# A change to a kernel

A Trainium2 kernel in raw Bass. Each change is traced through the code before it is run; then its result is given, and at the end why.

## The inputs

From the reference program:

~~~python
kernel_name = 'mk_vit_tower_d2_tok_img768_r4_787efd'
~~~

The reference program's inputs, by name, type and shape:

~~~text
x: float32 [64, 64, 64, 3]
L0_tok_W: float32 [768, 192]
L0_tok_b: float32 [192]
L0_tok_pos_emb: float32 [16, 192]
L0_attn_W_qkv: float32 [192, 576]
L0_attn_b_qkv: float32 [576]
L0_ffn_phi: float32 [4, 256, 192]
L0_ffn_w1: float32 [4, 192, 768]
L0_ffn_b1: float32 [4, 768]
L0_ffn_w2: float32 [4, 768, 192]
L0_ffn_b2: float32 [4, 192]
L1_attn_qA: float32 [192, 48]
L1_attn_qB: float32 [48, 192]
L1_attn_kA: float32 [192, 48]
L1_attn_kB: float32 [48, 192]
L1_attn_vA: float32 [192, 48]
L1_attn_vB: float32 [48, 192]
L1_attn_o_w: float32 [192, 192]
L1_ffn_Wg: float32 [192, 4]
L1_ffn_bg: float32 [4]
L1_ffn_Wge: float32 [4, 192, 8]
L1_ffn_bge: float32 [4, 8]
L1_ffn_W1: float32 [32, 192, 768]
L1_ffn_b1: float32 [32, 768]
L1_ffn_W2: float32 [32, 768, 192]
L1_ffn_b2: float32 [32, 192]
~~~

## The kernel

This version passes the check below. Parts that the changes do not touch are left out, as marked.

~~~python
import numpy as np
import concourse.bass as bass
from concourse import mybir
from contextlib import ExitStack
F32 = mybir.dt.float32
BF16 = mybir.dt.bfloat16
U32 = mybir.dt.uint32
I32 = mybir.dt.int32
ACT = mybir.ActivationFunctionType
ALU = mybir.AluOpType
AX = mybir.AxisListType
P = 128
IMAGES, PATCHES, D = 64, 16, 192
TOKENS = IMAGES * PATCHES
TILES = TOKENS // P
TILE_IMAGES = P // PATCHES
KD, NKD = 96, 2
PATCH_CHUNKS = 768 // P
EPS = 1e-5
BIG = float(2.0 ** 100)
SLOT_E, SLOTS, HID = 4, 256, 768
ALL_SLOTS = SLOT_E * SLOTS
SLOT_CHUNKS = ALL_SLOTS // P
HC = HID // P
HALF = HID // 2
# ... lines 26 to 31 stand in the diff
MOE_TILES = (TOPK * TOKENS + EXPERTS * (P - 1)) // P
LANE_BITS = 7
class Chain:
    def __init__(self, eng, sem, base=0, turn=None):
        self.eng, self.sem, self.base, self.n, self.turn = eng, sem, base, 0, turn
    def after(self, ins):
        self.n += 1
        ins.then_inc(self.sem, 1)
        self.eng.wait_ge(self.sem, self.base + self.n)
        if self.turn is not None:
            self.eng.sem_inc(self.turn, 1)
class Scope(ExitStack):
    ended = []
    def __init__(self, nc, stage):
        super().__init__()
        self.nc, self.stage = nc, stage
    def sb(self, name, shape, dt=F32):
        return self.enter_context(self.nc.sbuf_tensor(f"{self.stage}_{name}", shape, dt))
    def ps(self, name, shape, dt=F32):
        return self.enter_context(self.nc.psum_tensor(f"{self.stage}_{name}", shape, dt))
    def sem(self, name):
        sem = self.nc.alloc_semaphore(f"{self.stage}_{name}")
        Scope.ended.append(sem)
        return sem
    @staticmethod
    def retire(nc):
        nc.clear_and_free_semaphores(Scope.ended)
        nc.all_engine_barrier()
        Scope.ended = []
    def block(self):
        return self.enter_context(self.nc.Block())
def keep_busy(pe, g, bank, products):
    for _ in range(products):
        pe.matmul(bank[:, 0:P], g.ident[:], g.ident[:], start=True, stop=True)
def embed(nc, g, xT, tokW, pos_rows, tok_b_rows):
    with Scope(nc, "emb") as s:
        x_sb = s.sb("x", [P, PATCH_CHUNKS, TOKENS])
        w_sb = s.sb("w", [P, PATCH_CHUNKS, D])
        pos = s.sb("pos", [P, D])
        tokb = s.sb("tokb", [P, D])
        acc = [s.ps(f"acc{i}", [P, 512]) for i in range(TILES)]
        w_in = [s.sem(f"w_in{j}") for j in range(PATCH_CHUNKS)]
        rows_in, bias_ready, acc_ready, h_done = (s.sem(n) for n in ("rows_in", "bias_ready", "acc_ready", "h_done"))
        block = s.block()
        @block.sync
        def _(sp):
            for j in range(PATCH_CHUNKS):
                sp.dma_start(w_sb[:, j, :], tokW[:, j, :]).then_inc(w_in[j], 16)
                sp.dma_start(x_sb[:, j, :], xT[:, j, :]).then_inc(w_in[j], 16)
            sp.dma_start(g.phi[:], g.d_phi).then_inc(g.phi_in, 16)
            sp.dma_start(g.w1[:], g.d_w1).then_inc(g.w1_in, 16)
            sp.dma_start(g.w2[:], g.d_w2).then_inc(g.w2_in, 16)
        @block.scalar
        def _(act):
            act.dma_start(g.ident[:], g.d_ident).then_inc(g.ident_in, 16)
            act.dma_start(pos[:], pos_rows).then_inc(rows_in, 16)
            act.dma_start(tokb[:], tok_b_rows).then_inc(rows_in, 16)
        @block.tensor
        def _(pe):
            pe.wait_ge(g.ident_in, 16)
            keep_busy(pe, g, acc[-1], 6)
            for j in range(PATCH_CHUNKS):
                pe.wait_ge(w_in[j], 32)
                for i in range(TILES):
                    mm = pe.matmul(acc[i][:, 0:D], x_sb[:, j, i * P:(i + 1) * P], w_sb[:, j, :],
                                   start=(j == 0), stop=(j == PATCH_CHUNKS - 1))
                    if j == PATCH_CHUNKS - 1:
                        mm.then_inc(acc_ready, 1)
        @block.vector
        def _(dve):
            dve.wait_ge(rows_in, 32)
            dve.tensor_tensor(pos[:], pos[:], tokb[:], ALU.add).then_inc(bias_ready, 1)
            dve.wait_ge(bias_ready, 1)
            for i in range(TILES):
                dve.wait_ge(acc_ready, i + 1)
                dve.tensor_tensor(g.h[:, i, :], acc[i][:, 0:D], pos[:], ALU.add).then_inc(h_done, 1)
            dve.wait_ge(h_done, TILES)
def layernorm(nc, g, stage, banks=None, loads=(), loaded=None):
    with Scope(nc, stage) as s:
# ... lines 111 to 114 left out
        stats_ready, mv_ready, step, var_ready, sd_ready, xn_ready, t_ready, xnT_done = (
# ... lines 116 to 142 left out
        def _(pe):
            pe.wait_ge(g.ident_in, 16)
            keep_busy(pe, g, psT[-1], 16)
            for i in range(TILES):
                pe.wait_ge(xn_ready, i + 1)
                for k in range(NKD):
                    at = (i % 2 * NKD + k) * P
                    tr = pe.transpose(psT[i // 2][0:KD, at:at + P], g.xn[:, i, k * KD:(k + 1) * KD], g.ident[:])
                tr.then_inc(t_ready, 1)
        @block.scalar
        def _(act):
            act.wait_ge(var_ready, 1)
            act.activation(sd[:], ve[:], ACT.Sqrt).then_inc(sd_ready, 1)
            for j in range(TILES // 2):
                act.wait_ge(t_ready, 2 * j + 2)
                for k in range(NKD):
                    src = psT[j][0:KD, :].rearrange("p (i k c) -> p i k c", i=2, k=NKD)[:, :, k, :]
                    dst = g.xnT[:, k, 2 * j * P:(2 * j + 2) * P].rearrange("p (i c) -> p i c", i=2)
                    act.activation(dst, src, ACT.Copy).then_inc(xnT_done, 1)
HEADS_U = 6
KEYS_DEEP = 3
class Attend:
# ... lines 165 to 181 left out
    def scores(self, pe, u, operands):
# ... lines 183 to 186 left out
        for b in range(2):
            q, k = operands(u, b)
            mm = pe.matmul(self.sc[u % 2][:, b, 0:3 * P], q, k, start=True, stop=True)
        mm.then_inc(self.sc_ready, 1)
    def transposes(self, pe, u):
# ... lines 192 to 194 left out
        for hd in range(HEADS_U):
            tr = pe.transpose(self.pt[hd // 4][:, (hd % 4) * P:(hd % 4 + 1) * P], self.prob[:, u % 2, hd, :], self.g.ident[:])
# ... lines 197 to 238 left out
def attention0(nc, g, a):
    DH, GH = 16, 6
# ... lines 241 to 248 left out
        w_in, qk_ready, qk_done, v_ready, v_done, step = (
            s.sem(n) for n in ("w_in", "qk_ready", "qk_done", "v_ready", "v_done", "step"))
# ... lines 251 to 332 left out
            def finish(u):
                i, grp = u // 2, u % 2
                hs = g.h[:, i, grp * 96:(grp + 1) * 96]
                dve.wait_ge(t.av_ready, u + 1)
                dve.tensor_tensor(o[:, u % 2, :].rearrange("p (h d) -> p h d", h=GH),
                                  t.av[u % 2][:, 0:GH * DH].rearrange("p (h d) -> p h d", h=GH),
                                  t.rinv[:, u % 2, :].unsqueeze(2).to_broadcast([P, GH, DH]), ALU.mult).then_inc(t.av_done, 1)
                dve.wait_ge(t.av_done, u + 1)
                c.after(dve.tensor_tensor(hs, hs, o[:, u % 2, :], ALU.add))
# ... lines 342 to 353 left out
def attention1(nc, g, a):
    DH, GH, RANK = 32, 3, 48
# ... lines 356 to 358 left out
    with Scope(nc, "at1") as s:
# ... lines 360 to 368 left out
        w_in, rot_ready, low_ready, low_done, qk_ready, cs_done, rope_done, v_ready, v_done, oT_ready, o_ready, prob_ready, step = (
            s.sem(n) for n in ("w_in", "rot_ready", "low_ready", "low_done", "qk_ready", "cs_done", "rope_done", "v_ready",
                               "v_done", "oT_ready", "o_ready", "prob_ready", "step"))
# ... lines 372 to 385 left out
        parts = [(x, grp, half) for x in range(2) for grp in range(2) for half in range(2)]
# ... lines 387 to 470 left out
        def _(dve):
            c = Chain(dve, step)
            dve.wait_ge(w_in, 16 * len(loads))
            for x in range(2):
                src = wb[:, x, :].rearrange("p (h r d) -> p h r d", h=HEADS_U, r=2)
                dst = wr[:, x, :].rearrange("p (h r d) -> p h r d", h=HEADS_U, r=2)
                dve.tensor_scalar(dst[:, :, 0, :], src[:, :, 1, :], -1.0, None, ALU.mult).then_inc(rot_ready, 1)
                dve.tensor_copy(dst[:, :, 1, :], src[:, :, 0, :]).then_inc(rot_ready, 1)
            for n, (x, grp, half) in enumerate(parts):
                dst = (t.qT[0:KD] if x == 0 else t.kT[:])[:, grp, half * 512:(half + 1) * 512]
# ... lines 481 to 487 left out
            def finish(u):
                dve.wait_ge(o_ready, u + 1)
                dve.tensor_tensor(g.h[:, u, :], g.h[:, u, :], t.av[u % 2][:, 256:256 + D], ALU.add).then_inc(t.av_done, 1)
# ... lines 491 to 509 left out
def slot_weights(nc, g, CT, Dn, zn):
    with Scope(nc, "slw") as s:
# ... lines 512 to 520 left out
            s.sem(n) for n in ("step", "cl_ready", "lg_ready", "cmax_ready", "cexp_ready", "rz_ready", "cw_ready", "tp_ready",
                               "ct_done", "dl_ready", "dsub_ready", "dexp_ready", "dsum_ready", "dn_done"))
        block = s.block()
        def chunks(bank):
# ... lines 525 to 532 left out
        def _(pe):
            pe.wait_ge(g.phi_in, 16)
            def transposed(bank, src, ready):
                for c in range(SLOT_CHUNKS):
                    tr = pe.transpose(chunks(bank)[:, c, :], src[:, c * P:(c + 1) * P], g.ident[:])
                tr.then_inc(ready, 1)
            def logits(i):
                if i >= 2:
                    pe.wait_ge(lg_ready, i - 1)
                for half in range(2):
                    for k in range(NKD):
                        mm = pe.matmul(cl[:, i % 2, half, :], g.xnT[:, k, i * P:(i + 1) * P],
# ... lines 545 to 548 left out
            for i in range(TILES + 1):
# ... lines 550 to 554 left out
                if i >= 1:
                    pe.wait_ge(cw_ready, i)
# ... lines 557 to 562 left out
        def _(act):
            def leave(i):
                act.wait_ge(cl_ready, i + 1)
                if i >= 2:
                    act.wait_ge(dl_ready, i - 1)
                    act.wait_ge(cmax_ready, i - 1)
                act.activation(lg[:, i % 2, :].rearrange("p (a c) -> p a c", a=2), cl[:, i % 2], ACT.Copy).then_inc(lg_ready, 1)
            leave(0)
            for i in range(TILES + 1):
# ... lines 572 to 581 left out
                if i < TILES:
                    act.wait_ge(rz_ready, i + 1)
                    act.activation(ex[:, b, :], ex[:, b, :], ACT.Copy, scale=rz[:, b:b + 1]).then_inc(cw_ready, 1)
                if i >= 1:
                    act.wait_ge(tp_ready, i)
                    act.activation(tile(CT, i - 1), chunks(tp), ACT.Copy).then_inc(ct_done, 1)
                if i < TILES:
                    act.wait_ge(dsub_ready, i + 1)
                    act.activation(tile(Dn, i), tile(Dn, i), ACT.Exp).then_inc(dexp_ready, 1)
        @block.vector
        def _(dve):
# ... lines 593 to 603 left out
            for i in range(TILES):
# ... lines 605 to 609 left out
                dve.wait_ge(cexp_ready, SLOT_E * (i + 1))
                c.after(dve.tensor_reduce(zsum[:, b:b + 1], ze[:, b, :], AX.X, ALU.add))
                dve.reciprocal(rz[:, b:b + 1], zsum[:, b:b + 1]).then_inc(rz_ready, 1)
                if i + 1 < TILES:
                    maximum(i + 1)
                dve.wait_ge(rz_ready, i + 1)
                c.after(dve.tensor_scalar(zn[:, i, :], ze[:, b, :], rz[:, b:b + 1], None, ALU.mult))
                if i >= 1:
                    sums(i - 1)
            sums(TILES - 1)
        @block.gpsimd
        def _(pool):
            for i in range(TILES):
# ... lines 623 to 633 stand in the diff
        b_in, step, g_ready, one, rest1, two, three, b_done, g_out = (
# ... lines 635 to 650 stand in the diff
        @block.tensor
        def _(pe):
            pe.wait_ge(g.w1_in, 16)
# ... lines 654 to 680 stand in the diff
        @block.vector
        def _(dve):
            c = Chain(dve, step)
            dve.wait_ge(b_in, 16)
            c.after(dve.tensor_copy(bp[:, 0, :], b1f[:, 0, :]))
            c.after(dve.tensor_tensor(b1f[:, 1, :], b1f[:, 0, :], bp[:, 0, :], ALU.subtract))
            c.after(dve.tensor_copy(bp[:, 1, :], b1f[:, 1, :]))
            dve.tensor_tensor(bp[:, 2, :], b1f[:, 1, :], bp[:, 1, :], ALU.subtract).then_inc(b_done, 1)
# ... lines 689 to 900 stand in the diff
                                                  zn[:, bass.ds(t, 1), e:e + 1].rearrange("p o e -> p (o e)"),
                                                  acc[:], ALU.mult, ALU.add)
# ... lines 903 to 940 stand in the diff
    SETS = TILES * G1 + TILES
    LOWEST = float(np.finfo(np.float32).min)
    with Scope(nc, "rte") as s:
        wg = s.sb("wg", [KD, NKD, G1 + EXPERTS])
        bg = s.sb("bg", [P, G1 + EXPERTS])
        tri, ones = s.sb("tri", [P, P]), s.sb("ones", [P, P])
        tri32 = s.sb("tri32", [P, EXPERTS, EXPERTS])
        steps = s.sb("steps", [P, TILES])
        lane, tile_lane = s.sb("lane", [P, P]), s.sb("tile_lane", [P, MOE_TILES])
# ... lines 950 to 965 left out
        part = s.sb("part", [P, 2, 2, TILES, G1])
# ... lines 967 to 972 left out
        cnt, need, base, incl = (s.sb(n, [P, EXPERTS]) for n in ("cnt", "need", "base", "incl"))
# ... lines 974 to 976 left out
        val_ready, mask_ready, tile_ready, row_in_ready = (s.sem(n) for n in ("val_ready", "mask_ready", "tile_ready", "row_in_ready"))
        quarter = TILES * TOPK // 4
        c_in, lg_ready, ones_ready, diff_ready, exp_ready, sel_ready, pos_ready, in_ready, step = (
            s.sem(n) for n in ("c_in", "lg_ready", "ones_ready", "diff_ready", "exp_ready", "sel_ready", "pos_ready",
                               "in_ready", "step"))
        xn_out, row_ready, owner_ready, owner_out, slot_done = (
            s.sem(n) for n in ("xn_out", "row_ready", "owner_ready", "owner_out", "slot_done"))
# ... lines 984 to 990 left out
        def _(sp):
            sp.dma_start(xn_dram.rearrange("(i p) d -> p i d", p=P), g.xn[:]).then_inc(xn_out, 16)
            sp.wait_ge(xn_out, 16)
# ... lines 994 to 1002 left out
        def _(pe):
            pe.wait_ge(c_in, 16 * len(loads))
            for i in range(TILES):
                for k in range(NKD):
                    mm = pe.matmul(ps_lg[:, i * 36:(i + 1) * 36], g.xnT[:, k, i * P:(i + 1) * P], wg[:, k, :],
                                   start=(k == 0), stop=(k == NKD - 1))
            mm.then_inc(lg_ready, 1)
# ... lines 1010 to 1013 left out
            pe.matmul(ps_cnt[:, 0:EXPERTS], ones[:], cum[:, TILES, :], start=True, stop=True).then_inc(pos_ready, 1)
            pe.wait_ge(owner_ready, 1)
            pe.matmul(ps_cnt[0:1, P:P + MOE_TILES], owner[:], g.ident[:, 0:MOE_TILES], start=True, stop=True).then_inc(owner_out, 1)
            for n in range(TILES * TOPK):
# ... lines 1018 to 1020 left out
                mm = pe.matmul(ps_row[:, 0:2 * MOE_TILES], in_lane[:, n, :], row_in[:, n].rearrange("p a t -> p (a t)"), start=(n == 0), stop=(n == TILES * TOPK - 1))
# ... lines 1022 to 1027 left out
        def _(dve):
# ... lines 1029 to 1098 left out
            for n in range(0, TILES * TOPK, quarter):
                at = slice(n, n + quarter)
# ... lines 1101 to 1114 left out
def expert_tiles(nc, g, a, rt, xn_dram, y_dram):
    DEEP = 3
    ROUNDS = MOE_TILES // DEEP
    with Scope(nc, "ext") as s:
        w1 = s.sb("w1", [KD + 1, DEEP, NKD, HID])
        w2 = s.sb("w2", [P, DEEP, HC, D])
        b2 = s.sb("b2", [P, DEEP, D])
        x = s.sb("x", [P, DEEP, D])
        xT = s.sb("xT", [KD + 1, DEEP, NKD, P])
        H = s.sb("H", [P, DEEP, HC, P])
        y = s.sb("y", [P, DEEP, D])
        xi, yi = ([s.sb(f"{n}{i}", [P, 1], U32) for i in range(DEEP)] for n in ("xi", "yi"))
        hp = [s.ps(f"hp{i}", [P, 2, 512]) for i in range(DEEP)]
        xp, yp = s.ps("xp", [P, 512]), s.ps("yp", [P, 512])
        xi_ready, yi_ready, xp_ready, xT_done, hid_ready, gelu_done, y_ready, y_done, consts, turn = (
            s.sem(n) for n in ("xi_ready", "yi_ready", "xp_ready", "xT_done", "hid_ready", "gelu_done", "y_ready",
                               "y_done", "consts", "turn"))
        w1_in, w2_in, x_in, y_out = ([s.sem(f"{n}{i}") for i in range(DEEP)] for n in ("w1_in", "w2_in", "x_in", "y_out"))
        block = s.block()
        def program(eng, tile):
            for p in range(DEEP):
                tile(p, p, 0, True, False)
            with eng.Fori(1, ROUNDS - 1) as r:
                for p in range(DEEP):
                    tile(DEEP * r + p, p, r, False, False)
            for p in range(DEEP):
                tile(DEEP * (ROUNDS - 1) + p, p, ROUNDS - 1, False, True)
# ... lines 1142 to 1155 left out
        def _(pe):
            pe.wait_ge(consts, 1)
            def transpose_x(t, p, r):
# ... lines 1159 to 1161 left out
                for k in range(NKD):
                    tr = pe.transpose(xp[0:KD, k * P:(k + 1) * P], x[:, p, k * KD:(k + 1) * KD], g.ident[:])
                tr.then_inc(xp_ready, 1)
            def up(t, p, r, first):
# ... lines 1166 to 1169 left out
                for c in range(HC):
                    for k in range(NKD):
                        rows = KD + k
                        mm = pe.matmul(hp[p][:, c // 3, (c % 3) * P:(c % 3 + 1) * P], w1[0:rows, p, k, c * P:(c + 1) * P],
                                       xT[0:rows, p, k, :], start=(k == 0), stop=(k == NKD - 1))
                mm.then_inc(hid_ready, 1)
            def down(t, p, r):
                pe.wait_ge(w2_in[p], 32 * r + 32)
                pe.wait_ge(gelu_done, t + 1)
                if not isinstance(t, int) or t > 0:
                    pe.wait_ge(y_done, t)
                for c in range(HC):
                    mm = pe.matmul(yp[:, 0:D], H[:, p, c, :], w2[:, p, c, :], start=(c == 0), stop=(c == HC - 1))
                mm.then_inc(y_ready, 1)
# ... lines 1184 to 1233 left out
        def _(pool):
            def gather(t, p):
                pool.wait_ge(xi_ready, t + 1)
                pool.sem_inc(turn, 1)
                pool.indirect_dma_start(out=x[:, p, :], out_offset=None, in_=xn_dram,
                                        in_offset=bass.IndirectOffsetOnAxis(ap=xi[p][:], axis=0)).then_inc(x_in[p], 16)
            def scatter(t, p, r, first):
                pool.wait_ge(yi_ready, t + 1)
                pool.wait_ge(y_done, t + 1)
                if not first:
                    pool.wait_ge(y_out[(p - 1) % DEEP], 16 * (r + (p - 1) // DEEP) + 16)
                pool.sem_inc(turn, 1)
# ... lines 1246 to 1259 left out
            pool.wait_ge(turn, 2 * MOE_TILES)
def combine(nc, g, rt, y_dram, out):
    with Scope(nc, "cmb") as s:
        rows = s.sb("rows", [P, TILES, TOPK, D])
        row_in = [s.sem(f"row_in{i}") for i in range(TILES)]
        h_step = [s.sem(f"h_step{i}") for i in range(TILES)]
        by_choice = y_dram[0:TOPK * TOKENS].rearrange("(k i p) d -> i p k d", k=TOPK, i=TILES)
        block = s.block()
        def load(eng, i):
            eng.dma_start(rows[:, i], by_choice[i]).then_inc(row_in[i], 16)
# ... lines 1270 to 1274 left out
        def _(dve):
            for i in range(0, TILES, 2):
                dve.wait_ge(row_in[i], 16)
                dve.wait_ge(row_in[i + 1], 16)
                for k in range(TOPK):
                    for j in (i, i + 1):
                        if k > 0:
                            dve.wait_ge(h_step[j], k)
                        dve.scalar_tensor_tensor(g.h[:, j, :], rows[:, j, k, :], rt.gate[:, j, k:k + 1], g.h[:, j, :],
                                                 ALU.mult, ALU.add).then_inc(h_step[j], 1)
        @block.sync
        def _(sp):
            for i in range(0, TILES, 2):
                load(sp, i)
            for i in range(TILES):
                sp.wait_ge(h_step[i], TOPK)
                sp.dma_start(out[i * P:(i + 1) * P, :], g.h[:, i, :]).then_inc(g.out_done, 16)
            sp.wait_ge(g.out_done, 16 * TILES)
def routed_moe(nc, g, a, out):
    with Scope(nc, "rmoe") as s:
# ... lines 1295 to 1298 left out
        xn_dram = nc.dram_tensor("xn", (TOKENS, D), F32).ap()
        y_dram = nc.dram_tensor("y_by_choice", (TOPK * TOKENS + P, D), F32).ap()
        route(nc, g, a, rt, xn_dram)
        expert_tiles(nc, g, a, rt, xn_dram, y_dram)
        combine(nc, g, rt, y_dram, out)
def build(nc, a, out):
    Scope.ended = []
    with Scope(nc, "vit") as s:
        g = Globals()
        g.h = s.sb("h", [P, TILES, D])
# ... lines 1309 to 1324 stand in the diff
def layouts(x, L0_tok_W, L0_tok_b, L0_tok_pos_emb, L0_attn_W_qkv, L0_attn_b_qkv, L0_ffn_phi, L0_ffn_w1, L0_ffn_b1,
            L0_ffn_w2, L0_ffn_b2, L1_attn_qA, L1_attn_qB, L1_attn_kA, L1_attn_kB, L1_attn_vA, L1_attn_vB, L1_attn_o_w,
            L1_ffn_Wg, L1_ffn_bg, L1_ffn_Wge, L1_ffn_bge, L1_ffn_W1, L1_ffn_b1, L1_ffn_W2, L1_ffn_b2):
    c = np.ascontiguousarray
    kd = lambda w: c(np.asarray(w).reshape(NKD, KD, -1).transpose(1, 0, 2))
    rows = lambda v: c(np.broadcast_to(np.asarray(v).reshape(1, -1), (P, np.asarray(v).size)))
    x = np.asarray(x)
    patches = x.reshape(IMAGES, 4, 16, 4, 16, 3).transpose(0, 1, 3, 2, 4, 5).reshape(TOKENS, 768)
    a = {}
    a["xT"] = c(patches.T.reshape(PATCH_CHUNKS, P, TOKENS).transpose(1, 0, 2))
    a["tokW"] = c(np.asarray(L0_tok_W).reshape(PATCH_CHUNKS, P, D).transpose(1, 0, 2))
    a["pos_rows"] = c(np.tile(np.asarray(L0_tok_pos_emb), (TILE_IMAGES, 1)))
    a["tok_b_rows"] = rows(L0_tok_b)
    a["ident"] = np.eye(P, dtype=np.float32)
    a["wqkv"] = kd(L0_attn_W_qkv)
    bq = np.asarray(L0_attn_b_qkv)
    a["bqk"] = c(bq[0:2 * D].reshape(4, KD).T)
    a["bv_rows"] = rows(bq[2 * D:])
    p = np.arange(KD)
    a["head_mask0"] = (p[:, None] // 16 == np.arange(6)[None, :]).astype(np.float32)
    a["head_mask1"] = (p[:, None] // 32 == np.arange(3)[None, :]).astype(np.float32)
    q = np.arange(P)
    a["mask_q"] = c(np.tile(np.concatenate([
        (q[None, :] // PATCHES == np.arange(8)[:, None]), (q[None, :] % PATCHES == np.arange(16)[:, None])
    ]).astype(np.float32), (1, TILES)))
    mk = np.concatenate([(q[None, :] // PATCHES != np.arange(8)[:, None]),
                         (q[None, :] % PATCHES > np.arange(16)[:, None])]).astype(np.float32) * np.float32(-BIG)
    a["mask_k"] = c(np.broadcast_to(mk[:, None, :], (24, 6, P)))
# ... lines 1353 to 1359 stand in the diff
    both[:, :rank], both[:, 64:] = np.asarray(L1_attn_qA), np.asarray(L1_attn_kA)
    a["qkA"] = kd(both)
    a["qkB"] = np.zeros((64 + rank, 2, D), np.float32)
    a["qkB"][:rank, 0], a["qkB"][64:, 1] = np.asarray(L1_attn_qB), np.asarray(L1_attn_kB)
    a["vA"], a["vB"] = kd(L1_attn_vA), c(np.asarray(L1_attn_vB))
    a["o_w"] = kd(L1_attn_o_w)
    hd = 32
    inv = np.float32(1.0) / np.float32(10000.0) ** (np.arange(0, hd, 2, dtype=np.float32) / np.float32(hd))
    fr = np.outer(np.arange(PATCHES, dtype=np.float32), inv).astype(np.float32)
    emb = np.concatenate([fr, fr], -1)
    table = lambda f: c(np.tile(f(emb).astype(np.float32).T, (3, 512 // PATCHES)))
    a["cosT"], a["sinT"] = table(np.cos), table(np.sin)
    a["wgate"] = kd(np.concatenate([np.asarray(L1_ffn_Wg), np.asarray(L1_ffn_Wge).transpose(1, 0, 2).reshape(D, EXPERTS)], 1))
    a["bgate_rows"] = rows(np.concatenate([np.asarray(L1_ffn_bg), np.asarray(L1_ffn_bge).reshape(-1)]))
# ... lines 1374 to 1399 left out
~~~

## The check

Each version is built for the chip and then run in the instruction-level simulator with its race detector on. The run must end, and the outputs must be finite and agree with the reference within bounds. A version can fail by a data race, a semaphore race, a deadlock, NaN or inf, wrong values, a read of memory that it has not written, or a refusal by the build. The simulator fills memory that was never written with NaN and refuses most reads of bytes that still belong to an earlier tile.

## Change 1, to the kernel above

~~~diff
--- before.py
+++ after.py
@@ -26,6 +26,8 @@
 PAIRS = ((0, 0), (0, 1), (0, 2), (1, 0), (1, 1), (2, 0))
 PROWS = len(PAIRS) * PATCHES
 BROWS = PROWS + 3
+G_PIECES, D_PIECES = tuple(k for k, _ in PAIRS), tuple(k for _, k in PAIRS)
+G_STORED = 16 * (2 * 3 + len(PAIRS))
 G1, E1 = 4, 8
 EXPERTS = G1 * E1
 TOPK = 4
@@ -623,11 +625,12 @@
                 pool.wait_ge(dsum_ready, i + 1)
                 pool.tensor_tensor(by_image(tile(Dn, i)), by_image(tile(Dn, i)), spread(dsum[:, i % 2]), ALU.mult).then_inc(dn_done, 1)
             pool.wait_ge(dn_done, TILES)
-def hidden_pieces(nc, g, b1, g_dram, b_dram):
+def hidden_pieces(nc, g, Dn, b1, g_dram, d_dram, b_dram):
     WIDE = SLOT_E * HID
+    ALL = WIDE + ALL_SLOTS
     with Scope(nc, "hid") as s:
-        gp = s.sb("gp", [P, 2, 3, WIDE], BF16)
-        rest = s.sb("rest", [P, 2, HID])
+        gp = s.sb("gp", [P, 2, 3, ALL], BF16)
+        rest = s.sb("rest", [P, 2, ALL_SLOTS])
         b1f = s.sb("b1f", [P, 2, WIDE // P])
         bp = s.sb("bp", [P, 3, WIDE // P], BF16)
         gps = [s.ps(f"gps{i}", [P, 2, 512]) for i in range(4)]
@@ -635,16 +638,23 @@
             s.sem(n) for n in ("b_in", "step", "g_ready", "one", "rest1", "two", "three", "b_done", "g_out"))
         out_done = g.g_out
         block = s.block()
-        steps = [(i, e) for i in range(TILES) for e in range(SLOT_E)]
+        STEPS = SLOT_E + 1
+        steps = [(i, e) for i in range(TILES) for e in range(STEPS)]
+        def half_of(e):
+            return 512 if e == 0 else HALF
         @block.sync
         def _(sp):
             sp.dma_start(b1f[:, 0, :], b1).then_inc(b_in, 16)
             sp.wait_ge(b_done, 1)
             sp.dma_start(b_dram.rearrange("k (p c) -> p k c", p=P), bp[:]).then_inc(g_out, 16)
             for i in range(TILES):
+                sp.wait_ge(three, STEPS * i + 1)
+                for row, k in enumerate(D_PIECES):
+                    dst = d_dram[i * TILE_IMAGES:(i + 1) * TILE_IMAGES, row * PATCHES:(row + 1) * PATCHES, :]
+                    sp.dma_start(dst, gp[:, i % 2, k, WIDE:]).then_inc(out_done[i % 2], 16)
                 for half in range(2):
                     at = slice(half * WIDE // 2, (half + 1) * WIDE // 2)
-                    sp.wait_ge(three, SLOT_E * i + 2 * half + 2)
+                    sp.wait_ge(three, STEPS * i + 2 * half + 3)
                     for k in range(3):
                         sp.dma_start(g_dram[k, i * P:(i + 1) * P, at], gp[:, i % 2, k, at]).then_inc(out_done[i % 2], 16)
             sp.wait_ge(g_out, 16)
@@ -654,27 +664,32 @@
             for n, (i, e) in enumerate(steps):
                 if n >= 4:
                     pe.wait_ge(rest1, n - 3)
-                for half in range(2):
-                    for k in range(NKD):
-                        at = e * HID + half * HALF
-                        mm = pe.matmul(gps[n % 4][:, half, 0:HALF], g.xnT[:, k, i * P:(i + 1) * P],
-                                       g.w1[:, k, at:at + HALF], start=(k == 0), stop=(k == NKD - 1))
+                if e == 0:
+                    for c in range(SLOT_CHUNKS):
+                        mm = pe.transpose(gps[n % 4][:, c // 4, (c % 4) * P:(c % 4 + 1) * P], Dn[:, c, i * P:(i + 1) * P], g.ident[:])
+                else:
+                    for half in range(2):
+                        for k in range(NKD):
+                            at = (e - 1) * HID + half * HALF
+                            mm = pe.matmul(gps[n % 4][:, half, 0:HALF], g.xnT[:, k, i * P:(i + 1) * P],
+                                           g.w1[:, k, at:at + HALF], start=(k == 0), stop=(k == NKD - 1))
                 mm.then_inc(g_ready, 1)
         def piece(buf, k, e):
-            return gp[:, buf, k, e * HID:(e + 1) * HID].rearrange("p (a c) -> p a c", a=2)
-        def halves(x):
-            return x.rearrange("p (a c) -> p a c", a=2)
+            at = slice(WIDE, ALL) if e == 0 else slice((e - 1) * HID, e * HID)
+            return gp[:, buf, k, at].rearrange("p (a c) -> p a c", a=2)
+        def left(n, e):
+            return rest[:, n % 2, 0:2 * half_of(e)].rearrange("p (a c) -> p a c", a=2)
         @block.scalar
         def _(act):
             def second(n):
                 i, e = steps[n]
                 act.wait_ge(rest1, n + 1)
-                act.activation(piece(i % 2, 1, e), halves(rest[:, n % 2, :]), ACT.Copy).then_inc(two, 1)
+                act.activation(piece(i % 2, 1, e), left(n, e), ACT.Copy).then_inc(two, 1)
             for n, (i, e) in enumerate(steps):
                 act.wait_ge(g_ready, n + 1)
                 if i >= 2:
-                    act.wait_ge(out_done[i % 2], 96 * (i // 2))
-                act.activation(piece(i % 2, 0, e), gps[n % 4][:, :, 0:HALF], ACT.Copy).then_inc(one, 1)
+                    act.wait_ge(out_done[i % 2], G_STORED * (i // 2))
+                act.activation(piece(i % 2, 0, e), gps[n % 4][:, :, 0:half_of(e)], ACT.Copy).then_inc(one, 1)
                 if n >= 1:
                     second(n - 1)
             second(len(steps) - 1)
@@ -689,212 +704,168 @@
             def third(n):
                 i, e = steps[n]
                 dve.wait_ge(two, n + 1)
-                dve.tensor_tensor(piece(i % 2, 2, e), halves(rest[:, n % 2, :]), piece(i % 2, 1, e), ALU.subtract).then_inc(three, 1)
+                dve.tensor_tensor(piece(i % 2, 2, e), left(n, e), piece(i % 2, 1, e), ALU.subtract).then_inc(three, 1)
             for n, (i, e) in enumerate(steps):
                 dve.wait_ge(one, n + 1)
                 if n >= 2:
                     dve.wait_ge(three, n - 1)
-                dve.tensor_tensor(halves(rest[:, n % 2, :]), gps[n % 4][:, :, 0:HALF], piece(i % 2, 0, e), ALU.subtract).then_inc(rest1, 1)
+                dve.tensor_tensor(left(n, e), gps[n % 4][:, :, 0:half_of(e)], piece(i % 2, 0, e), ALU.subtract).then_inc(rest1, 1)
                 if n >= 1:
                     third(n - 1)
             third(len(steps) - 1)
-def slot_experts(nc, g, CT, Dn, zn, b2_rows, g_dram, b_dram):
-    TP = TILE_IMAGES // 2
+def slot_experts(nc, g, CT, zn, b2_rows, g_dram, d_dram, b_dram):
+    OPS, WIDTH = 6, 1024
+    BLOCKS = HID // 32
+    BODY = 2 * TILE_IMAGES
+    LOADS = len(PAIRS) + 1
+    ORDER = [0, 2, 4, 6, 1, 3, 5, 7]
     with Scope(nc, "sle") as s:
-        UT = s.sb("UT", [P, HC, SLOT_E, TILE_IMAGES, PATCHES])
-        H = s.sb("H", [P, 8, HID])
+        UT = s.sb("UT", [P, 2, BLOCKS, P])
+        H = s.sb("H", [P, 2, SLOT_CHUNKS * HID])
         G = s.sb("G", [BROWS, 2, SLOT_E * HID], BF16)
-        dp = s.sb("dp", [P, 2, SLOT_CHUNKS, BROWS], BF16)
-        rest = s.sb("rest", [P, 2, SLOT_CHUNKS, PATCHES])
         dT = s.sb("dT", [BROWS, 2, ALL_SLOTS], BF16)
         cw = s.sb("cw", [P, 2, SLOT_CHUNKS, 2 * PATCHES])
-        U = s.sb("U", [P, HID])
         b2 = s.sb("b2", [P, SLOT_E, D])
         acc = s.sb("acc", [P, D])
-        identb = s.sb("identb", [P, P], BF16)
         hp = [s.ps(f"hp{i}", [P, 2, 512]) for i in range(2)]
         up = s.ps("up", [P, 2, 512])
-        dps = s.ps("dps", [P, 1024], BF16)
-        tps = s.ps("tps", [P, 512])
-        b_in, consts, identb_ready, turn, step, pstep, pieces_ready, cw_ready, dps_ready, dT_ready, hid_ready, gelu_done, mix_done, \
-            u_ready, ut_ready, ut_done, y_ready, y_done = (s.sem(n) for n in (
-                "b_in", "consts", "identb_ready", "turn", "step", "pstep", "pieces_ready", "cw_ready", "dps_ready", "dT_ready", "hid_ready",
-                "gelu_done", "mix_done", "u_ready", "ut_ready", "ut_done", "y_ready", "y_done"))
+        yps = s.ps("yps", [P, 512])
+        b_in, cw_zero, ones, cw_ready, hid_ready, gelu_done, mix_done, ut_done, y_ready, y_done, turn, step = (
+            s.sem(n) for n in ("b_in", "cw_zero", "ones", "cw_ready", "hid_ready", "gelu_done", "mix_done", "ut_done",
+                               "y_ready", "y_done", "turn", "step"))
         g_in = [s.sem(f"g_in{i}") for i in range(2)]
-        cw_zero = s.sem("cw_zero")
         block = s.block()
-        G_STORED = 16 * 3 * 2 * TILES // 2
-        ORDER = [0, 2, 4, 6, 1, 3, 5, 7]
-        BEFORE = [[], [(1, 0)], [], [(1, 1)], [], [], [], []]
-        OWN = [[], [], [], [], [], [(0, 0)], [], [(0, 1)]]
-        POOL_STEPS = 5
-        def program(eng, pair):
-            pair(0, None, True, 0, None)
-            with eng.Fori(1, TP) as j:
-                pair(j, None, False, j, None)
-            with eng.Fori(1, TILES) as t:
-                pair(TP * t, t - 1, False, 0, None)
-                with eng.Fori(1, TP) as j:
-                    pair(TP * t + j, None, False, j, t)
+        def parts(k):
+            out = []
+            for j in range(2):
+                at, end = WIDTH * k + 512 * j, WIDTH * k + 512 * (j + 1)
+                while at < end:
+                    q = at // HID
+                    to = min(end, (q + 1) * HID)
+                    out.append((j, at - (end - 512), ORDER[q], at - q * HID, to - at))
+                    at = to
+            return out
+        def program(eng, image):
+            for m in range(BODY):
+                image(m, m, 0, True)
+            with eng.Fori(1, IMAGES // BODY) as r:
+                for m in range(BODY):
+                    image(BODY * r + m, m, r, False)
         @block.sync
         def _(sp):
             sp.dma_start(b2[:].rearrange("p e d -> p (e d)"), b2_rows).then_inc(b_in, 16)
             for p in range(2):
                 sp.dma_start(G[PROWS:BROWS, p, :], b_dram).then_inc(b_in, 16)
-            sp.wait_ge(g.g_out[0], G_STORED)
-            def pair(r, prev, first, j, tile):
-                if prev is not None:
-                    sp.wait_ge(g.g_out[1], G_STORED)
-                for p in range(2):
-                    n = 2 * r + p
-                    if not first:
-                        sp.wait_ge(hid_ready, 8 * n - 8)
-                    row = 0
-                    for k, copies in ((0, 3), (1, 2), (2, 1)):
-                        src = g_dram[k, bass.ds(n * PATCHES, PATCHES), :]
-                        for c in range(copies):
-                            sp.dma_start(G[row:row + PATCHES, p, :], src).then_inc(g_in[p], 16)
-                            row += PATCHES
-            program(sp, pair)
+            sp.wait_ge(g.g_out[0], G_STORED * TILES // 2)
+            def image(n, m, r, first):
+                p = m % 2
+                if first and m == TILE_IMAGES:
+                    sp.wait_ge(g.g_out[1], G_STORED * TILES // 2)
+                if not (first and m < 2):
+                    sp.wait_ge(hid_ready, OPS * (n - 1))
+                sp.dma_start(dT[0:PROWS, p, :], d_dram[bass.ds(n, 1)].rearrange("o r c -> (o r) c")).then_inc(g_in[p], 16)
+                for row, k in enumerate(G_PIECES):
+                    sp.dma_start(G[row * PATCHES:(row + 1) * PATCHES, p, :], g_dram[k, bass.ds(n * PATCHES, PATCHES), :]).then_inc(g_in[p], 16)
+            program(sp, image)
         @block.gpsimd
         def _(pool):
-            pool.memset(dp[:, :, :, PROWS:], 1.0).then_inc(consts, 1)
-            pool.wait_ge(consts, 1)
+            pool.memset(dT[PROWS:BROWS], 1.0).then_inc(ones, 1)
             pool.wait_ge(cw_zero, 1)
-            def pieces(n, p, first, image):
-                c = Chain(pool, pstep, base=POOL_STEPS * n, turn=turn)
-                if not first:
-                    pool.wait_ge(dps_ready, n - 1)
+            def image(n, m, r, first):
+                p = m % 2
+                if not (first and m < 2):
+                    pool.wait_ge(mix_done, 4 * n - 4)
                     pool.sem_inc(turn, 1)
-                q = PATCHES
-                src = Dn[:, :, bass.ds(image * PATCHES, PATCHES)]
-                d = dp[:, p]
-                c.after(pool.tensor_copy(d[:, :, 0:q], src))
-                c.after(pool.tensor_tensor(rest[:, p], src, d[:, :, 0:q], ALU.subtract))
-                c.after(pool.tensor_copy(d[:, :, q:2 * q], rest[:, p]))
-                c.after(pool.tensor_tensor(d[:, :, 2 * q:3 * q], rest[:, p], d[:, :, q:2 * q], ALU.subtract))
-                c.after(pool.tensor_copy(d[:, :, 3 * q:5 * q], d[:, :, 0:2 * q]))
-                pool.tensor_copy(d[:, :, 5 * q:6 * q], d[:, :, 0:q]).then_inc(pieces_ready, 1)
-            def pair(r, prev, first, j, tile):
-                for p in range(2):
-                    n = 2 * r + p
-                    pieces(n, p, first, n)
-                    if not first:
-                        pool.wait_ge(mix_done, 4 * n - 4)
-                        pool.sem_inc(turn, 1)
-                    pool.tensor_copy(cw[:, p, :, p * PATCHES:(p + 1) * PATCHES], CT[:, :, bass.ds(n * PATCHES, PATCHES)]).then_inc(cw_ready, 1)
-            program(pool, pair)
-            pieces(IMAGES, 0, False, IMAGES - 1)
+                pool.tensor_copy(cw[:, p, :, p * PATCHES:(p + 1) * PATCHES], CT[:, :, bass.ds(n * PATCHES, PATCHES)]).then_inc(cw_ready, 1)
+            program(pool, image)
+            pool.wait_ge(turn, IMAGES - 2)
         @block.tensor
         def _(pe):
             pe.wait_ge(b_in, 48)
-            pe.wait_ge(identb_ready, 1)
+            pe.wait_ge(ones, 1)
             pe.wait_ge(g.w2_in, 16)
-            def transpose_pieces(n, p, chunks):
-                if chunks[0] == 0:
-                    pe.wait_ge(pieces_ready, n + 1)
-                    pe.wait_ge(dT_ready, n)
-                for c in chunks:
-                    tr = pe.transpose(dps[0:BROWS, c * P:(c + 1) * P], dp[:, p, c, :], identb[:])
-                if chunks[-1] == SLOT_CHUNKS - 1:
-                    tr.then_inc(dps_ready, 1)
-            def mix(n, p, r, grp, half):
-                pe.wait_ge(gelu_done, 8 * n + 4 * grp + 4)
-                if half == 0 and grp == 0:
+            def hidden(n, p, k, start):
+                if not (start and k < 2):
+                    pe.wait_ge(gelu_done, OPS * n + k - 1)
+                for j, off, c, at, width in parts(k):
+                    mm = pe.matmul(hp[k % 2][:, j, off:off + width], dT[:, p, c * P:(c + 1) * P],
+                                   G[:, p, (c // 2) * HID + at:(c // 2) * HID + at + width], start=True, stop=True)
+                mm.then_inc(hid_ready, 1)
+            def mix(n, p, grp, pair, first_pair):
+                pe.wait_ge(gelu_done, OPS * n + 3 * grp + 3)
+                if grp == 0:
                     pe.wait_ge(cw_ready, n + 1)
-                if p == 0 and grp == 0 and not (isinstance(r, int) and r == 0):
-                    pe.wait_ge(u_ready, 2 * r - 1 + half)
-                for e in range(SLOT_E):
-                    mm = pe.matmul(up[32 * e:32 * e + 32, half, 0:HALF], cw[:, p, 2 * e + grp, :],
-                                   H[:, 4 * grp + e, half * HALF:(half + 1) * HALF],
-                                   start=(p == 0 and grp == 0), stop=(p == 1 and grp == 1))
-                mm.then_inc(mix_done, 1)
-            def transpose_u(r, part):
-                pe.wait_ge(u_ready, 2 * r + part + 1)
-                pe.wait_ge(ut_done, 2 * r + part + 1)
-                for c in range(3):
-                    at = (3 * part + c) * P
-                    tr = pe.transpose(tps[:, c * P:(c + 1) * P], U[:, at:at + P], g.ident[:])
-                tr.then_inc(ut_ready, 1)
-            def down(t):
-                pe.wait_ge(ut_done, 2 * TP * (t + 1) + 1)
-                for e in range(SLOT_E):
-                    for c in range(HC):
-                        mm = pe.matmul(tps[:, 0:D], UT[:, c, e, :, :], g.w2[:, e * HC + c, :],
-                                       start=(e == 0 and c == 0), stop=(e == SLOT_E - 1 and c == HC - 1))
-                mm.then_inc(y_ready, 1)
-            def pair(r, prev, first, j, tile):
-                for p in range(2):
-                    n = 2 * r + p
-                    start = first and p == 0
-                    if start:
-                        transpose_pieces(0, 0, range(SLOT_CHUNKS))
-                    pe.wait_ge(dT_ready, n + 1)
-                    pe.wait_ge(g_in[p], 96 * r + 96)
-                    for q in range(SLOT_CHUNKS):
-                        c = ORDER[q]
-                        if not (start and q < 2):
-                            pe.wait_ge(gelu_done, 8 * n + q - 1)
-                        for half in range(2):
-                            at = (c // 2) * HID + half * HALF
-                            mm = pe.matmul(hp[q % 2][:, half, 0:HALF], dT[:, p, c * P:(c + 1) * P],
-                                           G[:, p, at:at + HALF], start=True, stop=True)
-                        mm.then_inc(hid_ready, 1)
-                        if not start:
-                            for grp, half in BEFORE[q]:
-                                mix(n - 1, 1 - p, r - 1 + p, grp, half)
-                        for grp, half in OWN[q]:
-                            mix(n, p, r, grp, half)
-                        if q in (2, 4):
-                            transpose_pieces(n + 1, 1 - p, range(2 * q - 4, 2 * q))
-                        if q == (6, 0)[p] and not first:
-                            if tile is not None and p == 0:
-                                pe.wait_ge(y_done, tile)
-                            transpose_u(r - 1, p)
-                        if q == 6 and prev is not None and p == 1:
-                            down(prev)
-            program(pe, pair)
-            for grp, half in sum(BEFORE, []):
-                mix(IMAGES - 1, 1, IMAGES // 2 - 1, grp, half)
-            transpose_u(IMAGES // 2 - 1, 0)
-            transpose_u(IMAGES // 2 - 1, 1)
-            down(TILES - 1)
+                for half in range(2):
+                    if p == 0 and grp == 0 and not first_pair:
+                        pe.wait_ge(ut_done, 2 * pair - 1 + half)
+                    for e in range(SLOT_E):
+                        at = (4 * grp + e) * HID + half * HALF
+                        mm = pe.matmul(up[32 * e:32 * e + 32, half, 0:HALF], cw[:, p, 2 * e + grp, :], H[:, p, at:at + HALF],
+                                       start=(p == 0 and grp == 0), stop=(p == 1 and grp == 1))
+                    mm.then_inc(mix_done, 1)
+            def down(tile, par, blocks):
+                if blocks[0] == 0:
+                    pe.wait_ge(ut_done, 8 * tile + 8)
+                    if not isinstance(tile, int) or tile > 0:
+                        pe.wait_ge(y_done, tile)
+                for b in blocks:
+                    mm = pe.matmul(yps[:, 0:D], UT[:, par, b, :], g.w2[:, b, :], start=(b == 0), stop=(b == BLOCKS - 1))
+                if blocks[-1] == BLOCKS - 1:
+                    mm.then_inc(y_ready, 1)
+            def image(n, m, r, first):
+                p = m % 2
+                start = first and m == 0
+                j = m % TILE_IMAGES
+                def down_part(which):
+                    if 1 <= j <= 6 and not (first and m < TILE_IMAGES):
+                        tile = 2 * r + m // TILE_IMAGES - 1
+                        at = 4 * (j - 1) + 2 * which
+                        down(tile, (m // TILE_IMAGES - 1) % 2, range(at, at + 2))
+                if start:
+                    pe.wait_ge(g_in[0], 16 * LOADS)
+                else:
+                    pe.wait_ge(g_in[p], 16 * LOADS * (BODY // 2 * r + m // 2 + 1))
+                for which in range(2):
+                    hidden(n, p, 3 * which, start)
+                    hidden(n, p, 3 * which + 1, start)
+                    if not start:
+                        mix(n - 1, 1 - p, which, BODY // 2 * r + (m - 1) // 2, first and m <= 2)
+                    hidden(n, p, 3 * which + 2, start)
+                    down_part(which)
+            program(pe, image)
+            for grp in range(2):
+                mix(IMAGES - 1, 1, grp, IMAGES // 2 - 1, False)
+            down(TILES - 1, (TILES - 1) % 2, range(BLOCKS))
         @block.scalar
         def _(act):
             for k in range(2):
-                act.wait_ge(g.g_out[k], G_STORED)
-            def pair(r, prev, first, j, tile):
-                for p in range(2):
-                    n = 2 * r + p
-                    for q in range(SLOT_CHUNKS):
-                        act.wait_ge(hid_ready, 8 * n + q + 1)
-                        grp = q // 4
-                        if q % 4 == 0 and not (first and p == 0):
-                            act.wait_ge(mix_done, 4 * n + 2 * grp - 2)
-                        act.activation(H[:, q, :].rearrange("p (a c) -> p a c", a=2), hp[q % 2][:, :, 0:HALF],
-                                       ACT.Gelu_apprx_tanh).then_inc(gelu_done, 1)
-            program(act, pair)
+                act.wait_ge(g.g_out[k], G_STORED * TILES // 2)
+            def image(n, m, r, first):
+                p = m % 2
+                for k in range(OPS):
+                    act.wait_ge(hid_ready, OPS * n + k + 1)
+                    if k % 3 == 0 and not (first and m < 2):
+                        act.wait_ge(mix_done, 4 * n - 6 + 2 * (k // 3))
+                    act.activation(H[:, p, WIDTH * k:WIDTH * (k + 1)], hp[k % 2][:].rearrange("p a c -> p (a c)"),
+                                   ACT.Gelu_apprx_tanh).then_inc(gelu_done, 1)
+            program(act, image)
         @block.vector
         def _(dve):
             dve.memset(cw[:], 0.0).then_inc(cw_zero, 1)
-            dve.tensor_copy(identb[:], g.ident[:]).then_inc(identb_ready, 1)
-            dve.sem_inc(ut_done, 1)
             FIN = 4
-            def leave_pieces(n, p):
-                dve.wait_ge(dps_ready, n + 1)
-                dve.tensor_copy(dT[:, p, :], dps[0:BROWS, :]).then_inc(dT_ready, 1)
-            def leave_u(r, half):
-                dve.wait_ge(mix_done, 8 * r + 7 + half)
-                dve.tensor_copy(U[:, half * HALF:(half + 1) * HALF], up[:, half, 0:HALF]).then_inc(u_ready, 1)
-            def leave_ut(r, part, j):
-                dve.wait_ge(ut_ready, 2 * r + part + 1)
-                dve.tensor_copy(UT[:, 3 * part:3 * part + 3, :, bass.ds(2 * j, 2), :],
-                                tps[:, 0:3 * P].rearrange("p (c e o n) -> p c e o n", c=3, e=SLOT_E, n=PATCHES)).then_inc(ut_done, 1)
+            def leave(pair, m, r, first):
+                par, j = m // TILE_IMAGES, (m % TILE_IMAGES) // 2
+                for half in range(2):
+                    dve.wait_ge(mix_done, 8 * pair + 7 + half)
+                    if half == 0 and j == 0 and not first:
+                        dve.wait_ge(y_ready, 2 * r + par - 1)
+                    dve.transpose(UT[:, par, half * (BLOCKS // 2):(half + 1) * (BLOCKS // 2), 32 * j:32 * j + 32],
+                                  up[:, half, 0:HALF].rearrange("p (b c) -> p b c", c=32)).then_inc(ut_done, 1)
             def finish(t):
                 c = Chain(dve, step, base=FIN * t)
                 dve.wait_ge(y_ready, t + 1)
                 ht = g.h[:, bass.ds(t, 1), :].rearrange("p o d -> p (o d)")
-                dve.tensor_tensor(acc[:], tps[:, 0:D], ht, ALU.add).then_inc(y_done, 1)
+                dve.tensor_tensor(acc[:], yps[:, 0:D], ht, ALU.add).then_inc(y_done, 1)
                 dve.wait_ge(y_done, t + 1)
                 for e in range(SLOT_E):
                     op = dve.scalar_tensor_tensor(acc[:] if e < SLOT_E - 1 else ht, b2[:, e, :],
@@ -903,38 +874,26 @@
                     if e < SLOT_E - 1:
                         c.after(op)
                 op.then_inc(step, 1)
-            def pair(r, prev, first, j, tile):
-                if first:
-                    leave_pieces(0, 0)
-                j_before = TP - 1 if prev is not None else j - 1
-                if not first:
-                    leave_u(r - 1, 0)
-                    leave_u(r - 1, 1)
-                leave_pieces(2 * r + 1, 1)
-                if not first:
-                    leave_ut(r - 1, 0, j_before)
-                    leave_ut(r - 1, 1, j_before)
-                leave_pieces(2 * r + 2, 0)
-                if prev is not None:
-                    finish(prev)
+            def image(n, m, r, first):
+                if m % 2 == 0:
+                    return
+                tile = 2 * r + m // TILE_IMAGES
+                if m % TILE_IMAGES == TILE_IMAGES - 1 and not (first and m < TILE_IMAGES):
+                    finish(tile - 1)
+                leave(BODY // 2 * r + m // 2, m, r, first)
             dve.wait_ge(b_in, 48)
-            program(dve, pair)
-            for half in range(2):
-                leave_u(IMAGES // 2 - 1, half)
-            for part in range(2):
-                leave_ut(IMAGES // 2 - 1, part, TP - 1)
+            program(dve, image)
             finish(TILES - 1)
             dve.wait_ge(step, FIN * TILES)
 def soft_moe(nc, g, a):
+    g_dram = nc.dram_tensor("g_pieces", (3, TOKENS, SLOT_E * HID), BF16).ap()
+    d_dram = nc.dram_tensor("d_pieces", (IMAGES, PROWS, ALL_SLOTS), BF16).ap()
+    b_dram = nc.dram_tensor("b_pieces", (3, SLOT_E * HID), BF16).ap()
     with Scope(nc, "smoe") as s:
-        CT = s.sb("CT", [P, SLOT_CHUNKS, TOKENS])
         Dn = s.sb("Dn", [P, SLOT_CHUNKS, TOKENS])
-        zn = s.sb("zn", [P, TILES, SLOT_E])
-        g_dram = nc.dram_tensor("g_pieces", (3, TOKENS, SLOT_E * HID), BF16).ap()
-        b_dram = nc.dram_tensor("b_pieces", (3, SLOT_E * HID), BF16).ap()
-        slot_weights(nc, g, CT, Dn, zn)
-        hidden_pieces(nc, g, a["b1"], g_dram, b_dram)
-        slot_experts(nc, g, CT, Dn, zn, a["b2_rows"], g_dram, b_dram)
+        slot_weights(nc, g, g.CT, Dn, g.zn)
+        hidden_pieces(nc, g, Dn, a["b1"], g_dram, d_dram, b_dram)
+    return g_dram, d_dram, b_dram
 class Globals:
     pass
 def route(nc, g, a, rt, xn_dram):
@@ -1309,16 +1268,21 @@
         g.xn = s.sb("xn", [P, TILES, D])
         g.xnT = s.sb("xnT", [KD, NKD, TOKENS])
         g.ident = s.sb("ident", [P, P])
-        g.phi = s.sb("phi", [KD, NKD, ALL_SLOTS])
-        g.w1 = s.sb("w1", [KD, NKD, SLOT_E * HID])
-        g.w2 = s.sb("w2", [P, SLOT_E * HC, D])
         g.g_out = [nc.alloc_semaphore(f"pieces_out{i}") for i in range(2)]
         g.d_phi, g.d_w1, g.d_w2, g.d_ident = a["phi"], a["w1"], a["w2"], a["ident"]
         g.phi_in, g.w1_in, g.w2_in, g.ident_in, g.out_done = (nc.alloc_semaphore(n) for n in ("phi_in", "w1_in", "w2_in", "ident_in", "out_done"))
-        embed(nc, g, a["xT"], a["tokW"], a["pos_rows"], a["tok_b_rows"])
-        attention0(nc, g, a)
-        layernorm(nc, g, "ln1")
-        soft_moe(nc, g, a)
+        with Scope(nc, "keep") as kept:
+            g.w2 = kept.sb("w2", [P, HID // 32, D])
+            g.CT = kept.sb("CT", [P, SLOT_CHUNKS, TOKENS])
+            g.zn = kept.sb("zn", [P, TILES, SLOT_E])
+            with Scope(nc, "pre") as pre:
+                g.phi = pre.sb("phi", [KD, NKD, ALL_SLOTS])
+                g.w1 = pre.sb("w1", [KD, NKD, SLOT_E * HID])
+                embed(nc, g, a["xT"], a["tokW"], a["pos_rows"], a["tok_b_rows"])
+                attention0(nc, g, a)
+                layernorm(nc, g, "ln1")
+                stored = soft_moe(nc, g, a)
+            slot_experts(nc, g, g.CT, g.zn, a["b2_rows"], *stored)
         Scope.retire(nc)
         attention1(nc, g, a)
         routed_moe(nc, g, a, out)
@@ -1353,7 +1317,7 @@
     a["phi"] = kd(np.asarray(L0_ffn_phi).reshape(ALL_SLOTS, D).T)
     a["w1"] = kd(np.asarray(L0_ffn_w1).transpose(1, 0, 2).reshape(D, SLOT_E * HID))
     a["b1"] = c(np.asarray(L0_ffn_b1).reshape(P, SLOT_E * HID // P))
-    a["w2"] = c(np.asarray(L0_ffn_w2).reshape(SLOT_E * HC, P, D).transpose(1, 0, 2))
+    a["w2"] = c(np.asarray(L0_ffn_w2).reshape(SLOT_E, HID // 32, 32, D).transpose(0, 2, 1, 3).reshape(P, HID // 32, D))
     a["b2_rows"] = rows(L0_ffn_b2)
     rank = np.asarray(L1_attn_qA).shape[1]
     both = np.zeros((D, 64 + rank), np.float32)
~~~

### Trace

**Step 1. The hunks.**
- Constants: `G_PIECES`=(0,0,0,1,1,2), `D_PIECES`=(0,1,2,0,1,0), `G_STORED`=192. `PROWS`=96, `BROWS`=99.
- `hidden_pieces`: `gp` widens to 4096 columns and `rest` to 1024. There are five steps a tile. Step 0 transposes `Dn` into `gps`, and six extra stores a tile go to `d_dram` on `out_done`. The waits on `three` and `out_done` are rescaled.
- `slot_experts`: new `UT`, `H`, `yps`. `dp`, `U`, `dps`, `tps` and `identb` are removed. `dT` is loaded by DMA, the loop body is 16 images, and `dve.transpose` reads `up`. Waits on `hid_ready`, `gelu_done`, `mix_done`, `ut_done`, `y_ready`, `g_in` and `turn` are rewritten.
- `soft_moe`/`build`: `w2`, `CT`, `zn` move to scope `keep`, and `phi`, `w1` to scope `pre`. `slot_experts` runs after `pre` and `smoe` close.
- `layouts`: `w2` becomes [(e,c), block, D].

**Step 2. Counts in `hidden_pieces`.** Tile i raises `three` to 5i+1 after its D step, 5i+3 after experts 0–1 and 5i+5 after experts 2–3, which matches the SP waits. Each tile posts 12×16=192 on `out_done[i%2]`. ACT's `G_STORED * (i // 2)` is 192 at i=2 and 576 at i=6 and 7. Tile i's own stores need `three` of tile i, so only tile i−2's stores can fill that count. The eight fp32 transposes fill both banks of `gps[n%4]`, and step 0 reads all 512 columns of each. Whether `dma_start` pairs [8,16,1024] with [128,1024] is not shown; the element counts agree.

**Step 3. Which stores are awaited when the block ends?** SP ends on `sp.wait_ge(g_out, 16)`, the bias store only. The highest wait on `out_done` in this block is 576, and the final value is 768. The stores of tile 6 (from `gp[:,0]`) and tile 7 (from `gp[:,1]`) are therefore still unawaited when `gp` is freed. The Trainium skill, "DMA: Bandwidth & Descriptors", gives the completion semaphore as the ordering an author has for a DMA.

**Step 4. What lay over `gp` before?** `slot_experts` opened inside `smoe`, at the address where `hid` had started. Old `gp` is 2·3·3072·2=36864 bytes. Old `UT` (6·4·8·16·4=12288) plus old `H` (8·768·4=24576) is exactly 36864. `H` was written by ACT behind `act.wait_ge(g.g_out[k], G_STORED)`, and `UT` was written downstream of it. The tensors written early (`G`, `dp`, `cw`, `b2`, `identb` among them) lay above `gp`.

**Step 5. What lies over `gp` now?** These are bytes per partition, in allocation order from a common base. The allocator is not printed, so the addresses assume stack order; the exact fit in step 4 agrees with that.
- `h` 6144, `xn` 6144, `xnT` 8192, `ident` 512: ends at 20992.
- `w2` 18432, `CT` 32768, `zn` 128: ends at 72320.
- `phi` 8192, `w1` 24576, `Dn` 32768: ends at 137856.
- `gp[:,0]` occupies 137856–162432 and `gp[:,1]` 162432–187008. With `rest` and the bias tiles the peak is about 195500, well under 208 KiB.

`slot_experts` now starts at 72320:
- `UT` runs to 96896 and `H` to 146048.
- `G` is 146048–158336, `dT` 158336–162432, `cw` 162432–164480, `b2` 164480–167552, `acc` to 168320.

`G` and `dT` sit on pieces 1–2 of `gp[:,0]`. `cw` and `b2` sit on piece 0 of `gp[:,1]`.

**Step 6. Are the first writes to those four guarded?**
- `dve.memset(cw[:], 0.0)` is DVE's first instruction and has no wait.
- `sp.dma_start(b2[:]…)` and `sp.dma_start(G[PROWS:BROWS, p, :], b_dram)` come before `sp.wait_ge(g.g_out[0], …)`.
- `pool.memset(dT[PROWS:BROWS], 1.0)` is Pool's first instruction and has no wait.

`cw` and `b2` cover columns 0–2559 of `gp[:,1,0]`. Tile 7's stores `g_dram[0, 896:1024, at]` read those columns, and the half-1 stores are among SP's last DMAs in the earlier block. Sharing the SP queue does not help: the same DMA page warns that nothing orders DMAs across the 16 engines. No printed wait joins these writes to `g_out` reaching 768, so they are unordered against in-flight reads of the same SBUF bytes.

**Step 7. Loads in `slot_experts`.** Each image posts 7×16=112 on `g_in[p]`. PE waits 112 at n=0 and n=1, 112·9 at n=16 and 112·32 at n=63. SP reloads slot p after `hid_ready` ≥ 6(n−1), when image n−2's six ops are done, so only one image is in flight per semaphore. DRAM reads of tile 0 follow `g_out[0]`=768, and image 8 follows `g_out[1]`=768. The memset of `dT` starts at partition 96, apart from the DMA's rows 0–95, and PE waits on `ones`.

**Step 8. `hp` and `H`.** `parts(0)` gives (0,0,c0,0,512), (1,0,c0,512,256), (1,256,c2,0,256), so both banks are fully written. Each matmul is a single `start=True, stop=True` product. The Trainium skill, "PSUM — Partial Sum Buffer", says that `first_mm` clears bits and leaves data, so the neighbouring columns survive. Op 6n+k waits `gelu_done` 6n+k−1, which is the reader two ops back. ACT overwrites `H[:,p]` after `mix_done` 4n−6 (group 0 of image n−2) and 4n−4 (group 1). `ORDER[4*grp+e]` equals `2*e+grp`, the index used in `cw`.

**Step 9. `up`, `cw`, `UT`, `yps`.**
- Pair q ends half 0 at `mix_done` 8q+7 and half 1 at 8q+8, as `leave` waits, and the halves are separate banks.
- Pair q+1 restarts half h after `ut_done` 2q+1+h.
- Pool rewrites `cw[:,p]` after 4n−4. `turn` counts images 2–63, which is 62.
- The 32×32 block transpose yields partition 32e+c, block b, column token, and the new `w2` layout matches that.
- `down` covers blocks 0–23 over j=1–6 and waits `ut_done` 8·tile+8 and `y_done` tile.
- `leave` for tile T waits `y_ready` T−1, the end of `down(T−2)`.
- PSUM use is 7 banks.

**Step 10. Is there a cycle?** `down(0)` at image 9 needs `ut_done` 8, which needs `mix_done` 32, issued during image 8. `finish(0)` at m=15 needs `y_ready` 1, issued at image 14. At the end come `finish(6)`, `leave(31)` after the trailing mixes (256), `down(7)` and `finish(7)`. Each wait is met by earlier work. The write of `acc` in `finish(t+1)` follows `finish(t)` through `ut_done` and `y_ready`.

**Step 11. Weighing.** The pipeline counts, layouts and space close. The builder's handling of the 3-D `dve.transpose`, the mixed-shape store and the larger loop bodies is not shown, and the verdict does not rest on it. The fault met first is at the start of `slot_experts`. Moving that function out of `pre` and `smoe` puts `G`, `dT`, `cw` and `b2` on the freed `gp`. Their unguarded first writes meet the stores of tiles 6 and 7, which no printed line has awaited. The missing order holds on every schedule, so the race detector is expected to report a data race in SBUF.

Verdict before the run: it fails with a data race (chance of passing: 14 in 100).

### Result

The version failed with a data race.

~~~text
RaceCondition: Single-core race (core 0)
WRITE(sle_dT) without proper synchronization with prior op READ(hid_gp) that updates pieces_out0 to 624, but this WRITE only waited on pieces_out0 >= 576. The prior op is SDMA packets on HWDGE queue of SP (qSPDynamicHW) engines 0,1,2,3,4,5,6,7 (#100 on engine 0).
Prior Instruction I-2061 :  SP DMACopy out=[dt.bfloat16@d_pieces_set+4751360:[[98304, 8], [1024, 16], [1, 1024]]] in=[dt.bfloat16@hid_gp_set+11264:[[24576, 128], [1, 1], [1, 1024]]] queue=qSPDynamicHW mode=Copy oob_is_err=True cce_op=AluOpType.bypass single_packet=False ant_dge_precooked=False  update:S[pieces_out0]+=16
Current Instruction I-3360 :  PL Memset out=[dt.bfloat16@sle_dT_set+196608:[[2048, 3], [1, 2048]]] mode=Const constant=16256  update:S[sle_ones]++1
~~~

## Trying a fix

Steps 3 and 6 found it: 624 = 576 + 3·16 marks tile 6's third D store, reading `gp[:,0]`, against Pool's `ones` memset of `dT`. One wait for both totals of `out_done` before `hid` frees `gp` also covers `cw`, `b2` and `G`.

~~~diff
--- before.py
+++ after.py
@@ -658,4 +658,6 @@
                     for k in range(3):
                         sp.dma_start(g_dram[k, i * P:(i + 1) * P, at], gp[:, i % 2, k, at]).then_inc(out_done[i % 2], 16)
+            for done in out_done:
+                sp.wait_ge(done, G_STORED * TILES // 2)
             sp.wait_ge(g_out, 16)
         @block.tensor
~~~

Each semaphore ends at 192·4 = 768, so both waits are reachable and follow every store of `gp`. The end of the block then carries that order to Pool, DVE and SP before any reuse. No space or count changes. The remaining risk is a fault in `slot_experts` that the early race hid, such as the 32×32 transposes or a loop-body wait; steps 7 to 10 recount these and find them closed. Chance of passing: 79 in 100.

The patched version failed with a data race.

~~~text
RaceCondition: Serialization hazard (Pool instruction with Q7 core 0 writing SBUF partitions 96-111 then Pool instruction with Q7 core 6 writing SBUF partitions 96-111): the earlier instruction is Pool instruction #62 and engine Pool is only synchronized with Pool instructions through #61 when the current instruction issues; two Q7 cores both reading, or both writing, the same 16 SBUF partitions at the same time can corrupt data and hang the Pool engine (seen on trn2 hardware). Make the Pool engine wait for the earlier instruction's completion before it issues the current one.
Earlier instruction:
I-3362 :  PL Memset out=[dt.bfloat16@sle_dT_set+196608:[[2048, 3], [1, 2048]]] mode=Const constant=16256  update:S[sle_ones]++1
Current instruction:
[cut]
~~~

### A second try, on top of the first

The run shows that the first fault is gone: the memset of `dT` now passes the stores of `gp`, and a hazard that it hid shows. The named Memset writes partitions 96–98. Pool counts its Q7 cores from the operand's start partition, so core 0 writes in the group 96–111. The message cuts the current instruction, which is likely the first `pool.tensor_copy` into `cw`: it starts at partition 0, so core 6 writes 96–111. Between the two stands only `pool.wait_ge(cw_zero, 1)`, DVE's count. The change dropped `consts` and its Pool wait, and left `ones` to PE alone. The repair has to make Pool wait for its own memset. The later `cw` copies all start at partition 0 and keep one core on each group.

~~~diff
--- before.py
+++ after.py
@@ -773,4 +773,5 @@
         def _(pool):
             pool.memset(dT[PROWS:BROWS], 1.0).then_inc(ones, 1)
+            pool.wait_ge(ones, 1)
             pool.wait_ge(cw_zero, 1)
             def image(n, m, r, first):
~~~

The wait holds Pool's first copy until the memset has completed, so cores 0 and 6 cannot both write partitions 96–111. The memset raises `ones` once without waiting for anything, so no deadlock follows, and PE's wait for the same count is unaffected. No space changes. What remains is a fault further on in `slot_experts`, since both failures so far came at its first Pool instructions; its counts close when recounted. Chance of passing: 80 in 100.

The patched version passed the check.

The run confirms both waits together: the patch cures the race on `gp` and the hazard between the Q7 cores (not run on a chip). It gives up the overlap of the last stores with the constant loads, the memsets and the first image loads of `slot_experts`, where the waits on `g.g_out` are now redundant. Waits on `g.g_out` before the first writes of SP, DVE and Pool in `slot_experts` would also mend the race on `gp`, but not the hazard between the Q7 cores; no run tested that.

## Why change 1 failed

In the original kernel `UT` and `H` covered `gp` exactly, behind ACT's wait on `g.g_out`.

The second fault rests on the Trainium skill, "GPSIMD Engine Reference": consecutive Pool instructions are no barrier between Q7 cores. In the original, `pool.wait_ge(consts, 1)` directly followed the memset of `dp`, and that memset started at partition 0 like the other Pool operands there, so each core kept its own 16 partitions. The change both moved the memset to partition 96 and dropped the wait.

On a chip a late store could carry 1.0 from partitions 96–98 into `d_pieces` (not run).

The trace in hindsight. Steps 3, 5 and 6 decided the first fault. Steps 3 and 5 hold, and so does step 6 for the memsets of Pool and DVE. For SP's own loads of `b2` and `G`, step 6 goes too far in saying that sharing the queue does not help: within one ring, which is one queue of one DMA engine, a later packet's write comes after an earlier packet's read, so these loads are unordered only against reads on other engines. Step 6 dwelt on `cw` and `b2` against tile 7, while the message reports `dT` against tile 6, a write that step 6 also listed. Step 5 rested on assumed stack allocation, and the reported pair agrees with it. Step 7 had PE wait on `ones` but did not ask what orders Pool's own next instruction behind the memset; that was the second fault. The doubts in steps 2 and 11 on the mixed-shape store, the 3-D `dve.transpose` and the loop bodies are settled for the build and simulator by the patched version, which passed.

To carry over. When a change moves a stage out of a scope or resizes its buffers, recompute which new tensors land on freed SBUF that stores may still be reading. Check that the first write to each, memsets and constant loads included, follows the full count of those stores' semaphore.
